# A change to a kernel

A Trainium2 kernel in raw Bass. Each change is traced through the code before it is run; then its result is given, and at the end why.

## The inputs

From the reference program:

~~~python
kernel_name = 'mk_gnn_ffn_d1_gnn_r8_639efb'
_drawn_inputs = setup_inputs
def setup_inputs(seed: int=0):
    np.random.seed(seed)
    _w = jnp.asarray
    def _rec_inputs():
        import jax
        import jax.numpy as jnp
        _gk = jax.random.key(seed)
        x = -0.000202 + 1 * jax.random.normal(jax.random.fold_in(_gk, 1), (6250, 256), jnp.float32)
        src = jax.random.randint(jax.random.fold_in(_gk, 2), (100000,), 0, 6250, jnp.int32)
        dst = jax.random.randint(jax.random.fold_in(_gk, 3), (100000,), 0, 6250, jnp.int32)
        _o = jnp.argsort(dst, stable=True)
        src = src[_o]
        dst = dst[_o]
        return (x, src, dst)
    x, src, dst = _rec_inputs()
    def _L0_gnn_setup():
        import jax, jax.numpy as jnp
        import numpy as np
        N_NODES = 3125
        N_EDGES = 50000
        D = 256
        key = jax.random.key(seed)
        k1, k2, k3, k4, k5 = jax.random.split(key, 5)
        feat = jax.random.normal(k1, (N_NODES, D), dtype=jnp.float32)
        src = jax.random.randint(k2, (N_EDGES,), 0, N_NODES, dtype=jnp.int32)
        dst = jax.random.randint(k3, (N_EDGES,), 0, N_NODES, dtype=jnp.int32)
        a = float(np.sqrt(6.0 / (D + D)))
        W1 = jax.random.uniform(k4, (D, D), minval=-a, maxval=a, dtype=jnp.float32)
        W2 = jax.random.uniform(k5, (D, D), minval=-a, maxval=a, dtype=jnp.float32)
        b = jnp.zeros((D,), dtype=jnp.float32)
        return {'feat': feat, 'W1': W1, 'W2': W2, 'b': b, 'src': src, 'dst': dst}
    _L0_gnn_all = _L0_gnn_setup()
    _L0_gnn_in = {k: v for k, v in _L0_gnn_all.items() if k in ('W1', 'W2', 'b')}
    del _L0_gnn_all
    def _L0_ffn_setup():
        import jax, jax.numpy as jnp
        import numpy as np
        C = 256
        HID = 1024
        E = 8
        TEMP = 1.0
        key = jax.random.key(seed)
        ks = jax.random.split(key, 7)
        x = jax.random.normal(ks[0], (8, 2048, C), dtype=jnp.float32)
        W1 = jax.random.normal(ks[1], (C, HID), dtype=jnp.float32) * 0.02
        b1 = jnp.zeros((HID,), dtype=jnp.float32)
        Wg = jax.random.normal(ks[2], (HID, E), dtype=jnp.float32) * 0.02
        bg = jnp.zeros((E,), dtype=jnp.float32)
        Wd = jax.random.normal(ks[3], (E, HID, C), dtype=jnp.float32) * 0.02
        bd = jnp.zeros((E, C), dtype=jnp.float32)
        return {'x': x, 'W1': W1, 'b1': b1, 'Wg': Wg, 'bg': bg, 'Wd': Wd, 'bd': bd}
    _L0_ffn_all = _L0_ffn_setup()
    _L0_ffn_in = {k: v for k, v in _L0_ffn_all.items() if k in ('W1', 'b1', 'Wg', 'bg', 'Wd', 'bd')}
    del _L0_ffn_all
    return {'x': x, 'src': src, 'dst': dst, 'L0_gnn_W1': _L0_gnn_in['W1'], 'L0_gnn_W2': _L0_gnn_in['W2'], 'L0_gnn_b': _L0_gnn_in['b'], 'L0_ffn_W1': _L0_ffn_in['W1'], 'L0_ffn_b1': _L0_ffn_in['b1'], 'L0_ffn_Wg': _L0_ffn_in['Wg'], 'L0_ffn_bg': _L0_ffn_in['bg'], 'L0_ffn_Wd': _L0_ffn_in['Wd'], 'L0_ffn_bd': _L0_ffn_in['bd']}
def setup_inputs(seed=0):
    import zlib
    import numpy as np
    out = dict(_drawn_inputs(seed))
    spreads = {'L0_gnn_b': (0.0, 0.8),
     'L0_ffn_b1': (0.0, 0.567),
     'L0_ffn_bg': (0.0, 0.394),
     'L0_ffn_bd': (0.0, 0.562)}
    factors = {'L0_gnn_W2': 3.847, 'L0_ffn_Wg': 2.843, 'L0_ffn_Wd': 3.247}
    for name, (base, spread) in spreads.items():
        noise = np.random.default_rng([zlib.crc32(name.encode()), seed]).standard_normal(out[name].shape)
        drawn = base * np.exp(spread * noise) if base else spread * noise
        out[name] = jnp.asarray(drawn.astype(out[name].dtype))
    for name, factor in factors.items():
        out[name] = (out[name] * factor).astype(out[name].dtype)
    return out
~~~

## The kernel

This version passes the check below. Parts that the changes do not touch are left out, as marked.

~~~python
from contextlib import ExitStack
import concourse.bass as bass
from concourse import mybir
F32 = mybir.dt.float32
BF16 = mybir.dt.bfloat16
F16 = mybir.dt.float16
I32 = mybir.dt.int32
ALU = mybir.AluOpType
ACT = mybir.ActivationFunctionType
AX = mybir.AxisListType
P = 128
N = 6250
D = 256
NE = 100000
HID = 1024
EX = 8
KD = D // P
KH = HID // P
NT = (N + P - 1) // P
# ... lines 20 to 23 left out
ET = 4
GE = ET * P
NG = -(-NE // GE)
NET = NG * ET
WIN = 64
PER = 4
NI = NG // PER
LATE = 2
assert NI == NT and NI * PER == NG
# ... lines 33 to 40 left out
HT = NET // HC
NJ = (N + EX * (P - 1)) // P
UN = 4
WC = 4
WI = EX * KH // WC
assert NJ % UN == 0
EPS = 1e-5
# ... lines 48 to 53 stand in the diff
    def __call__(self, ins):
        ins.then_inc(self.sem, 1)
        self.k += 1
        self.eng.wait_ge(self.sem, self.base + self.k)
    def at(self, base):
# ... lines 59 to 61 left out
def build(nc, x, src, dst, gnn_w1, gnn_w2, gnn_b, w1, b1, wg, bg, wd, bd, out):
    ctx = ExitStack()
    with ctx:
        ctx.enter_context(nc.allow_non_contiguous_dma("small transposed bias loads"))
        def sb(name, shape, dt=F32):
            return ctx.enter_context(nc.sbuf_tensor(name, shape, dt))
        def bank(name):
            return ctx.enter_context(nc.psum_tensor(name, [P, 512], F32))
        def sem(name):
            return ctx.enter_context(nc.semaphore(name))
        g_dram = nc.dram_tensor("g_scratch", (NT * P, 2 * D), F16, kind="Internal").ap()
        tok_dram = nc.dram_tensor("tok_scratch", (NT * P, 2 * D), F32, kind="Internal").ap()
        accT = sb("accT", [P, KD, ACCW])
        big = sb("big", [P, EX * KH * D])
        wd_sb = big[:, :].rearrange("p (e c n) -> p (e c) n", e=EX, c=KH)
        xs = big[:, 0:NT * D].rearrange("p (t d) -> p t d", d=D)
        slow_oh = big[:, 0:ET * SW // 2].bitcast(F16).rearrange("p (j w) -> p j w", j=ET)
        slow_iota = big[:, ET * SW:ET * SW + SW]
# ... lines 80 to 84 left out
        WORK = PER * ET * D + 2 * KH * P
        arena = sb("arena", [P, WORK + KD * HID + 2 * KD * D + 2 * KD * P])
        work = arena[:, 0:WORK]
        rows = work[:, 0:PER * ET * D].rearrange("p (s d) -> p s d", s=PER)
# ... lines 89 to 100 stand in the diff
        b1_sb = sb("b1_sb", [P, KH])
        wg_sb = sb("wg_sb", [P, KH, EX])
        bg_sb = sb("bg_sb", [P, EX])
        src_idx = sb("src_idx", [P, NET], I32)
        dstf = sb("dstf", [P, NET + ET])
        cnt_row = sb("cnt_row", [1, ACCW], BF16)
        cnt_t = sb("cnt_t", [1, P])
        rel = sb("rel", [P, NET + ET])
        acc0 = accT[:, 0, :]
        acc1 = accT[:, 1, :]
        nat = lambda k: work[0:BR, k * NB * P:(k + 1) * NB * P]
# ... lines 112 to 115 left out
        bins_hi = arena[:, 0:2 * (NHI * HT // 2)].bitcast(BF16).rearrange("p (s b t) -> p s b t", s=2, t=HT)
# ... lines 117 to 124 left out
        iota_f = sb("iota_f", [P, P])
        lo_c = sb("lo_c", [P, HT], BF16)
        hi_c = sb("hi_c", [P, HT], BF16)
        lim_i = sb("lim_i", [P, NG], I32)
        limf = sb("limf", [P, NG])
        basef = sb("basef", [P, NG])
        base_i = sb("base_i", [1, NG], I32)
        flag_i = sb("flag_i", [1, 1], I32)
        small = sb("small", [P, 8])
        idx = sb("idx", [P, PER, ET], I32)
        ones_f = sb("ones_f", [P, 1], F16)
        woh = sb("woh", [P, 2, ET, WIN], F16)
# ... lines 137 to 149 left out
        lT = sb("lT", [P, 2 * KD, P])
# ... lines 151 to 165 left out
        logits = sb("logits", [P, NT, EX])
# ... lines 167 to 172 left out
        ident_h = sb("ident_h", [P, P], F16)
        bd_sb = acc1[:, 0:EX * D]
        w1h = acc1[:, EX * D:EX * D + KD * HID].bitcast(F16).rearrange("p (a k n) -> p a k n", a=2, k=KD)
        hf = acc1[:, EX * D + KD * HID:EX * D + KD * HID + 2 * KH * P].rearrange("p (b n) -> p b n", b=2)
        bigh = big[:, :].bitcast(F16)
        xTh = xT[:, :, :, :].rearrange("p b k n -> p b (k n)").bitcast(F16)\
            .rearrange("p b (q n) -> p b q n", q=2 * KD)
        LE = NT * EX
        carved = [0]
        def carve(n, dt=F32):
            at = carved[0]
            carved[0] += n
            assert carved[0] <= ACCW
            return acc0[:, at:at + n] if dt == F32 else acc0[:, at:at + n].bitcast(dt)
        te_view = lambda a: a.rearrange("p (t e) -> p t e", e=EX)
        et_view = lambda a: a.rearrange("p (e t) -> p e t", e=EX)
        ra, rb, oneh = te_view(carve(LE)), te_view(carve(LE)), te_view(carve(LE))
        oneh_h = sb("oneh_h", [P, NT, EX], BF16)
        tot, cum, keep = et_view(carve(LE)), et_view(carve(LE)), et_view(carve(LE))
        mx, prob, pos, plo, phi, valid = (carve(NT) for _ in range(6))
# ... lines 193 to 198 stand in the diff
        te_i = carve(EX, I32)
        one8 = sb("one8", [P, EX])
        zeros_h = sb("zeros_h", [P, P], BF16)
# ... lines 202 to 209 stand in the diff
        gring = sb("gring", [P, UN], I32)
        sring = sb("sring", [P, UN], I32)
        trow = [rows[:, s, 0:2 * D] for s in range(UN)]
        trow_h = [rows_h[:, s, 2 * D:4 * D] for s in range(UN)]
        obuf = [rows[:, s, 2 * D:3 * D] for s in range(UN)]
        yb = rows[:, 0, 3 * D:4 * D]
        bkA = [bank("bkA0"), bank("bkA1")]
        bkC = bank("bkC")
        bkT = bank("bkT")
        bkE = bank("bkE")
        bkH = [bank("bkH0"), bank("bkH1")]
        bkL = bank("bkL")
        bkT2 = (bkT, bkL)
        bkY = (bkE, bkC)
        segc = [b[0:1, KD * WIN:(KD + 1) * WIN] for b in bkA]
        segp = [b[:, 0:KD * WIN].rearrange("p (h w) -> p h w", h=KD) for b in bkA]
        pads_set = sem("pads_set"); edges_in = sem("edges_in"); x_in = sem("x_in"); weights_in = sem("weights_in")
        consts = sem("consts"); pool_own = sem("pool_own"); dve_own = sem("dve_own")
        nat_ready = sem("nat_ready"); tables_t = sem("tables_t"); tables_read = sem("tables_read")
        centred = sem("centred")
        sums_done = sem("sums_done"); mean_ready = sem("mean_ready"); ssq_done = sem("ssq_done"); scales = sem("scales")
        hist_oh = sem("hist_oh"); hist_used = sem("hist_used"); hist_in = sem("hist_in")
        deg_read = sem("deg_read"); slow_own = sem("slow_own"); act_own = sem("act_own"); hist_own = sem("hist_own"); edge_own = sem("edge_own")
        g_hi_dve = sem("g_hi_dve"); g_hi = sem("g_hi"); g_lo = sem("g_lo"); g_stored = [sem(f"g_stored{s}") for s in range(3)]; acc_zero = sem("acc_zero")
        dst_ready = sem("dst_ready"); base_bc = sem("base_bc"); viol_ready = sem("viol_ready"); viol_sum = sem("viol_sum")
        flag_ready = sem("flag_ready")
        slow_idx = sem("slow_idx"); slow_landed = sem("slow_landed"); slow_oh_ready = sem("slow_oh_ready")
        slow_sum = sem("slow_sum"); slow_added = sem("slow_added")
        idx_in = [sem(f"idx_in{s}") for s in range(PER)]
        landed = [sem(f"landed{s}") for s in range(PER)]
        oh_ready = sem("oh_ready"); seg_done = sem("seg_done"); seg_added = sem("seg_added")
        xt_in = sem("xt_in"); fu_ready = sem("fu_ready"); fu_t = sem("fu_t"); l_ready = sem("l_ready")
        e_done = sem("e_done"); e_ready = sem("e_ready"); ss_ready = sem("ss_ready"); nrm_ready = sem("nrm_ready"); var_ready = sem("var_ready"); sd_ready = sem("sd_ready"); roots = sem("roots"); x2_ready = sem("x2_ready")
        xn_ready = sem("xn_ready"); xn_t = sem("xn_t"); xt_ready = sem("xt_ready")
# ... lines 244 to 250 stand in the diff
        stored = [sem(f"stored{s}") for s in range(UN)]
        t2_done = sem("t2_done"); t2_read = sem("t2_read"); h2_done = sem("h2_done"); gelu2 = sem("gelu2")
        row_ready = sem("row_ready"); norm_hi = sem("norm_hi"); max_ready = sem("max_ready"); max_sum = sem("max_sum")
        scales_set = sem("scales_set"); wd_max = sem("wd_max"); wd_split = sem("wd_split"); w1_hi = sem("w1_hi")
        w1_split = sem("w1_split"); h_hi = sem("h_hi"); h_split = sem("h_split")
        y_done = sem("y_done"); y_read = sem("y_read"); o_ready = sem("o_ready"); slots_used = sem("slots_used")
        ticks = sem("ticks")
        def wait_count(eng, s, value):
            eng.wait_ge(s, value)
            if not isinstance(value, int):
                eng.sem_inc(ticks, 1)
        block = ctx.enter_context(nc.Block())
        STORES = [len(range(q, NT // GC, 3)) for q in range(3)]
# ... lines 264 to 267 left out
        def edge_loop(eng, body, at_wd1=None):
            for i in range(SEG1):
                body(i)
            if at_wd1 is None:
                with eng.Fori(SEG1, NI) as i:
                    body(i)
            else:
                with eng.Fori(SEG1, WD1) as i:
                    body(i)
# ... lines 277 to 282 stand in the diff
            for k, e in enumerate((src, dst)):
                full = (NB - 1) * BR
                sp.dma_start(nat_i[k][:, 0:NB - 1, :],
                             e[0:full * P].rearrange("(b p c) -> p b c", p=BR, c=P)).then_inc(edges_in, 16)
# ... lines 287 to 297 left out
            for c in range(7):
                sp.wait_ge(g_lo, c + 1)
                sp.dma_start(g_dram[GC * c * P:GC * (c + 1) * P, :].rearrange("(t p) d -> p t d", p=P),
# ... lines 301 to 303 left out
            with sp.If(general != 0):
                with sp.Fori(0, NG) as n:
                    sp.wait_ge(slow_sum, n * NSW + 1)
                    sp.dma_start(idx[:, 0, :], src_idx[:, bass.ds(n * ET, ET)]).then_inc(slow_idx, 16)
                sp.wait_ge(slow_landed, NG * ET * 16)
            for s in range(PER):
                sp.dma_start(idx[:, s, :], src_idx[:, s * ET:(s + 1) * ET]).then_inc(idx_in[s], 16)
# ... lines 311 to 315 left out
            def ahead(i, last):
                for s in range(PER):
                    if not last:
                        sp.wait_ge(landed[s], (i + 1) * (ET * 16))
                        sp.dma_start(idx[:, s, :], src_idx[:, bass.ds((i + 1) * (PER * ET) + s * ET, ET)])\
# ... lines 321 to 323 left out
            def store(i):
                if isinstance(i, int) and i < LATE:
# ... lines 326 to 333 left out
            with sp.Fori(SEG1, SEG1 + WI) as i:
                at = bass.ds((i - SEG1) * WC, WC)
                sp.dma_start(wd_sb[:, at, :], wd_chunks[:, at, :]).then_inc(wd_in, 16)
# ... lines 337 to 347 left out
            sp.wait_ge(slots_ready, 1)
# ... lines 349 to 362 left out
        def _(pool):
            own = Chain(pool, pool_own)
# ... lines 365 to 369 left out
            own(pool.memset(ident[:, :], 0.0))
# ... lines 371 to 373 left out
            own(pool.memset(row0[:, :], 0.0))
            pool.memset(row0[0:1, :], 1.0).then_inc(consts, 1)
            pool.iota(lim_i[:, :], pattern=[[P, NI], [0, PER]], base=-P * (LATE - 1), channel_multiplier=0)\
                .then_inc(consts, 1)
            pool.iota(tid_i[:, :], pattern=[[P, NT]], base=1, channel_multiplier=1).then_inc(consts, 1)
            pool.iota(rank8_i[:, :], pattern=[[-1, EX]], base=EX, channel_multiplier=0).then_inc(consts, 1)
            own(pool.memset(upper[:, :], 1.0))
# ... lines 381 to 399 left out
            with pool.If(general != 0):
                with pool.Fori(0, NG) as n:
                    wait_count(pool, slow_idx, (n + 1) * 16)
                    wait_count(pool, slow_sum, n * NSW + 1)
                    for j in range(ET):
                        gather(0, j, slow_landed)
                wait_count(pool, slow_sum, NG * NSW + 1)
            def body(i):
                for s in range(PER):
                    wait_count(pool, idx_in[s], (i + 1) * 16)
                    if not (isinstance(i, int) and i == 0):
                        wait_count(pool, seg_done, i * PER + s - (PER - 1))
                    for j in range(ET):
# ... lines 413 to 419 left out
            wait_count(pool, scales_set, 1)
            w1_scaled = hf.rearrange("p b n -> p (b n)")
            pool.tensor_scalar(w1_scaled, w1_flat, scale[:, 1:2], None, ALU.mult).then_inc(w1_hi, 1)
            wait_count(pool, w1_hi, 1)
# ... lines 424 to 429 stand in the diff
                pool.indirect_dma_start(trow[s], None, tok_dram[:, :],
                                        bass.IndirectOffsetOnAxis(gring[:, s:s + 1], 0)).then_inc(tok_in[s], 16)
            def scatter(u, s):
                wait_count(pool, si_in[s], (u + 1) * 16)
# ... lines 434 to 438 left out
            with pool.Fori(1, NJ // UN) as u:
# ... lines 440 to 442 left out
            for s in range(UN):
                scatter(NJ // UN - 1, s)
            for s in range(UN):
                wait_count(pool, stored[s], 16 * (NJ // UN))
        @block.scalar
        def _(act):
# ... lines 449 to 470 left out
            for c in range(NT // GC):
                if c >= 3:
                    act.wait_ge(g_stored[c % 3], 16 * (c // 3))
                for q in range(GC - 1):
                    t = c * GC + q
# ... lines 476 to 478 left out
            for dst_t, src_t in (
                (gw_sb[:, 0:KD, :], gnn_w1.rearrange("(k p) n -> p k n", p=P)),
                (gw_sb[:, KD:2 * KD, :], gnn_w2.rearrange("(k p) n -> p k n", p=P)),
# ... lines 482 to 484 left out
                (wg_sb[:, :, :], wg.rearrange("(c p) e -> p c e", p=P)),
# ... lines 486 to 488 left out
            def tile_head(t, first=False):
                act.wait_ge(xt_in, (t + 1) * 16)
                if not first:
                    act.wait_ge(fu_t, t)
                at = bass.ds(t, 1)
# ... lines 494 to 507 stand in the diff
                act.wait_ge(e_ready, t + 1)
                act.activation(sqj[:, :], emb2[:, :], ACT.Square, accum_out=ss[:, :]).then_inc(ss_ready, 1)
                act.wait_ge(ss_ready, t + 1)
                act.activation(nrm[:, :], ss[:, :], ACT.Sqrt).then_inc(nrm_ready, 1)
# ... lines 512 to 514 left out
                act.activation(xT[:, 0, :, :], bkL[:, 0:D].rearrange("p (k n) -> p k n", k=KD), ACT.Copy)\
# ... lines 516 to 519 left out
            def body(i):
                if isinstance(i, int) and i < LATE:
                    return
                t = i - LATE
                if not (isinstance(t, int) and t == 0):
                    tile_gelu(t - 1, isinstance(t, int) and t == 1)
                tile_norms(t)
                tile_head(t + 1)
            edge_loop(act, body)
            tile_norms(NT - 2)
            tile_head(NT - 1)
# ... lines 531 to 537 stand in the diff
                act.wait_ge(t2_done, j + 1)
                act.activation(xTh[:, s % 2, :, :], bkT2[s % 2][:, :].rearrange("p (q n) -> p q n", q=2 * KD), ACT.Copy)\
                    .then_inc(t2_read, 1)
            def gelu_tile(j, s, first):
                for b in (0, 1):
                    hb = (bkH if s % 2 == 0 else bkA)[b]
# ... lines 544 to 546 left out
                    for c in range(4 * b, 4 * b + 4):
                        ins = act.activation(hf[:, s % 2, c * P:(c + 1) * P], hb[:, (c % 4) * P:(c % 4 + 1) * P],
                                             ACT.Gelu, bias=b1_sb[:, c:c + 1], scale=inv[:, 0:1])
# ... lines 550 to 558 left out
            with act.Fori(1, NJ // UN - 1) as u:
                steps(u, False, False)
            steps(NJ // UN - 1, False, True)
        @block.vector
        def _(dve):
            own = Chain(dve, dve_own)
            dve.wait_ge(consts, 13)
            dve.tensor_copy(iota_f[:, :], iota_i[:, 0:P])
            dve.tensor_copy(ident_h[:, :], ident[:, :])
# ... lines 568 to 573 stand in the diff
            own(dve.tensor_scalar(part_i, hist_i, 7, None, ALU.arith_shift_right))
            own(dve.tensor_copy(hist_hi, part_i))
            dve.wait_ge(edges_in, 6 * 16)
            for k in (0, 1):
                dve.tensor_copy(nat_f[k], nat_i[k]).then_inc(nat_ready, 1)
            H = 4 * BR
            def table(banks, k, out_t, least):
                dve.wait_ge(tables_t, k + 1)
                dve.tensor_scalar(out_t[:, 0:H], banks[0][:, 0:H], least, None, ALU.max)
                own(dve.tensor_scalar(out_t[:, H:NET], banks[1][:, 0:NET - H], least, None, ALU.max))
            table((bkT, bkE), 0, src_idx, 0.0)
            table(bkH, 1, dstf, -1.0)
            dve.memset(rel[:, NET:NET + ET], -FAR)
            dve.sem_inc(dst_ready, 1)
            dve.wait_ge(base_bc, 1)
            own(dve.tensor_copy(basef[:, :], bkL[:, 0:NG]))
# ... lines 590 to 592 left out
            def hist_chunk(c, half):
                chunk_own.at(c * HIST_OWN)
                chunk_own(dve.tensor_copy(lo_c[:, :], hist_lo[:, bass.ds(c * HT, HT)]))
                chunk_own(dve.tensor_copy(hi_c[:, :], hist_hi[:, bass.ds(c * HT, HT)]))
                for q in range(NHI):
                    dve.tensor_scalar(bins_hi[:, half, q, :], hi_c[:, :], float(q), None, ALU.is_equal)
                dve.wait_ge(hist_used, c + 1)
                for q in range(NLO):
                    ins = dve.tensor_scalar(bins_lo[:, q, :], lo_c[:, :], float(q), None, ALU.is_equal)
                ins.then_inc(hist_oh, 1)
                at, d = bass.ds(c * HT, HT), dstf[:, bass.ds(c * HT, HT)]
                rc, v, v2 = rel[:, at], viol[:, at], viol2[:, at]
                chunk_own(dve.tensor_tensor(rc.rearrange("p (n j) -> p n j", j=ET), d.rearrange("p (n j) -> p n j", j=ET),
                                            basef[:, bass.ds(c * (HT // ET), HT // ET)].unsqueeze(2)
                                            .to_broadcast([P, HT // ET, ET]), ALU.subtract))
                chunk_own(dve.tensor_scalar(v, rc, 0.0, None, ALU.is_lt))
                chunk_own(dve.scalar_tensor_tensor(v2, rc, float(WIN), v, ALU.is_ge, ALU.add))
# ... lines 610 to 614 left out
            dve.tensor_tensor(viol2[:, 0:NG], basef[:, :], limf[:, :], ALU.is_lt)
            own(dve.tensor_reduce(small[:, 0:1], viol, AX.X, ALU.add))
            dve.wait_ge(hist_used, HC + 1)
            own(dve.tensor_scalar(deg[:, :], bkC[:, 0:NT], 1.0, None, ALU.max))
            dve.wait_ge(ssq_done, 1)
            own(dve.tensor_scalar(ssq[:, :], ssq[:, :], 1.0 / D, EPS, ALU.mult, ALU.add))
            dve.sem_inc(deg_read, 1)
            dve.wait_ge(roots, 1)
            dve.reciprocal(rs[:, :], deg[:, :])
            own(dve.reciprocal(rstd[:, :], ssq[:, :]))
            own(dve.tensor_tensor(gsc[:, :], rs[:, :], rstd[:, :], ALU.mult))
            own(dve.tensor_scalar(gsc[:, :], gsc[:, :], GS, None, ALU.mult))
            dve.sem_inc(scales, 1)
            dve.tensor_tensor(nb[:, :], nmean[:, :], rstd[:, :], ALU.mult)
            own(dve.tensor_scalar(deg[:, :], deg[:, :], GS, None, ALU.mult))
# ... lines 630 to 632 left out
            own(dve.tensor_reduce(small[:, 1:2], viol2[:, 0:NG], AX.X, ALU.add))
            dve.tensor_tensor(small[:, 2:3], small[:, 0:1], small[:, 1:2], ALU.add).then_inc(viol_ready, 1)
# ... lines 635 to 682 left out
            def windows(n, slot2):
                dve.tensor_tensor(woh[:, slot2, :, :], iota_f[:, 0:WIN].unsqueeze(1).to_broadcast([P, ET, WIN]),
                                  rel[:, bass.ds(n * ET, ET)].unsqueeze(2).to_broadcast([P, ET, WIN]),
                                  ALU.is_equal).then_inc(oh_ready, 1)
            def accumulate(n, s):
# ... lines 688 to 693 left out
                dve.sem_inc(seg_added, 1)
            loop_own = Chain(dve, edge_own)
            def piece0(t, first):
# ... lines 697 to 704 left out
                dve.tensor_tensor(lT[:, KD:2 * KD, :], fT, g, ALU.mult).then_inc(l_ready, 1)
                dve.wait_ge(l_ready, t + 1)
            def piece1(t, first):
                dve.wait_ge(e_done, t + 1)
                loop_own(dve.tensor_scalar(reff[:, :], bkE[:, D:D + 1], 0.5, reffs[:, bass.ds(t, 1)], ALU.is_gt, ALU.mult))
                loop_own(dve.scalar_tensor_tensor(emb[:, :], bkE[:, 0:D], reff[:, :], gb_sb[:, :], ALU.mult, ALU.add))
                if not first:
                    dve.wait_ge(xn_t, t)
                dve.scalar_tensor_tensor(emb2[:, :], emb[:, :], 0.01, emb[:, :], ALU.mult, ALU.max)\
                    .then_inc(e_ready, 1)
            def piece2(t, first):
# ... lines 716 to 721 left out
                dve.scalar_tensor_tensor(x2, emb2[:, :], rn[:, :], xin[:, :], ALU.mult, ALU.add).then_inc(x2_ready, 1)
# ... lines 723 to 728 left out
                xn, parts = emb2[:, :], xcat[:, D:2 * D].bitcast(F16)
                dve.tensor_scalar(xn, x2, mv[:, 0:1], rstd2[:, :], ALU.subtract, ALU.mult).then_inc(xn_ready, 1)
                dve.wait_ge(xn_ready, t + 1)
                dve.tensor_scalar(parts[:, 0:D], xn, GS, None, ALU.mult).then_inc(norm_hi, 1)
# ... lines 733 to 735 left out
            def piece3(t, first):
                if not first:
                    dve.wait_ge(lg_done, t)
                    dve.tensor_tensor(logits[:, bass.ds(t - 1, 1), :], bkC[:, 0:EX].unsqueeze(1),
                                      bg_sb[:, :].unsqueeze(1), ALU.add).then_inc(lg_read, 1)
            PIECES = (piece0, piece1, piece2, piece3)
            OWN_EDGE, OWN_TILE = PER, 6
            def body(i):
                tile = not (isinstance(i, int) and i < LATE)
                loop_own.at(i * OWN_EDGE + (i - LATE) * OWN_TILE if tile else i * OWN_EDGE)
                for s in range(PER):
                    n = i * PER + s
                    if not (isinstance(i, int) and n == 0):
# ... lines 749 to 751 left out
                    if tile:
                        PIECES[s](i - LATE, isinstance(i, int) and i == LATE)
# ... lines 754 to 758 left out
            def set_scales():
# ... lines 760 to 766 left out
                own(dve.tensor_scalar(bound[:, 0:3], bkT[:, 0:3], 1e-30, None, ALU.max))
                own(dve.scalar_tensor_tensor(bound[:, 3:4], bound[:, 1:2], float(D), bound[:, 2:3], ALU.mult, ALU.add))
                own(dve.tensor_scalar(pow2[:, :].bitcast(I32), bound[:, :].bitcast(I32), 0x7F800000, None,
                                      ALU.bitwise_and))
                own(dve.reciprocal(scale[:, :], pow2[:, :]))
                own(dve.tensor_scalar(scale[:, :], scale[:, :], 2.0 ** 14, None, ALU.mult))
                dve.tensor_scalar(inv[:, 0:1], pow2[:, 1:2], 2.0 ** -14 / GS, None, ALU.mult)
                own(dve.tensor_scalar(inv[:, 1:2], pow2[:, 0:1], 2.0 ** -28, None, ALU.mult))
                own(dve.tensor_scalar(inv[:, 1:2], inv[:, 1:2], pow2[:, 3:4], None, ALU.mult))
# ... lines 776 to 778 left out
            def wd_split_piece(i):
# ... lines 780 to 782 left out
                wd_own.at(q * WD_OWN)
                wd_own(dve.tensor_scalar(wtmp_h[:, :, 0, :], rows4, scale[:, 0:1], None, ALU.mult))
                wd_own(dve.scalar_tensor_tensor(wtmp_h[:, :, 1, :], rows4, scale[:, 0:1], wtmp_h[:, :, 0, :], ALU.mult,
                                                ALU.subtract))
# ... lines 787 to 798 left out
            with dve.Fori(WD1 + WI, NI) as i:
                body(i)
            loop_own.at(NI * OWN_EDGE + (NI - LATE) * OWN_TILE)
            piece0(NT - 2, False)
# ... lines 803 to 810 stand in the diff
            loop_own(dve.tensor_tensor(logits[:, NT - 1, :], bkC[:, 0:EX], bg_sb[:, :], ALU.add))
            r = loop_own
            by_e = lambda a: a[:, :].unsqueeze(2).to_broadcast([P, NT, EX])
            by_t = lambda a: a[:, :].unsqueeze(1).to_broadcast([P, NT, EX])
            dve.memset(keep[:, :, 1:NT], 1.0)
            dve.memset(keep[:, :, 0:1], 0.0)
            r(dve.tensor_reduce(mx[:, :], logits[:, :, :], AX.X, ALU.max))
# ... lines 818 to 824 stand in the diff
            r(dve.tensor_tensor(oneh[:, :, :], by_e(mx), by_t(rank8), ALU.is_equal))
            r(dve.tensor_scalar(valid[:, :], tid[:, :], float(N), None, ALU.is_le))
            r(dve.tensor_tensor(oneh[:, :, :], oneh[:, :, :], by_e(valid), ALU.mult))
            dve.tensor_copy(oneh_h[:, :, :], oneh[:, :, :]).then_inc(oneh_ready, 1)
            dve.wait_ge(ranks, 1)
            r(dve.tensor_copy(tot[:, :, :], bkE[:, 0:LE].rearrange("p (t e) -> p e t", e=EX)))
            r(dve.tensor_tensor_scan(cum[:, :, :].rearrange("p e t -> p (e t)"),
                                     keep[:, :, :].rearrange("p e t -> p (e t)"),
                                     tot[:, :, :].rearrange("p e t -> p (e t)"), 0.0, ALU.mult, ALU.add))
            r(dve.tensor_scalar(te[:, :], cum[:, :, NT - 1], float(P - 1), None, ALU.add))
# ... lines 835 to 837 left out
            r(dve.tensor_tensor_scan(tinc[:, :], one8[:, :], te[:, :], 0.0, ALU.mult, ALU.add))
            r(dve.tensor_tensor(tstart[:, :], tinc[:, :], te[:, :], ALU.subtract))
            r(dve.tensor_scalar(tstart[:, :], tstart[:, :], float(P), None, ALU.mult))
            r(dve.tensor_tensor(cum[:, :, :], cum[:, :, :], tot[:, :, :], ALU.subtract))
            r(dve.tensor_tensor(cum[:, :, :], cum[:, :, :], tstart[:, :].unsqueeze(2).to_broadcast([P, EX, NT]), ALU.add))
            r(dve.tensor_tensor(rb[:, :, :], bkT[:, 0:LE].rearrange("p (t e) -> p t e", e=EX),
                                cum[:, :, :].rearrange("p e t -> p t e"), ALU.add))
            r(dve.tensor_tensor(rb[:, :, :], rb[:, :, :], oneh[:, :, :], ALU.mult))
            r(dve.tensor_reduce(pos[:, :], rb[:, :, :], AX.X, ALU.add))
            r(dve.tensor_scalar(valid[:, :], valid[:, :], -1.0, FAR, ALU.add, ALU.mult))
            r(dve.tensor_tensor(pos[:, :], pos[:, :], valid[:, :], ALU.add))
            r(dve.tensor_copy(pos_i[:, :], pos[:, :]))
            dve.tensor_scalar(plo_i[:, :], pos_i[:, :], P - 1, None, ALU.bitwise_and)
# ... lines 851 to 871 stand in the diff
            r(dve.tensor_copy(sidx[:, :], sidf[:, :]))
            dve.sem_inc(slots_ready, 1)
            dve.wait_ge(bd_in, 16)
            def split(u, s, first):
                j = u * UN + s
                for b in (0, 1):
                    half = slice(b * (KH * P // 2), (b + 1) * (KH * P // 2))
# ... lines 879 to 884 left out
                    dve.scalar_tensor_tensor(lo, hf[:, s % 2, half], scale[:, 3:4], hi, ALU.mult, ALU.subtract)\
                        .then_inc(h_split, 1)
            def finish(u, s):
                j = u * UN + s
                e = dve.value_load(jexp_i[0:1, bass.ds(j, 1)], min_val=0, max_val=EX - 1)
                dve.wait_ge(y_done, j + 1)
                if not (isinstance(j, int) and j == 0):
                    dve.wait_ge(o_ready, j)
                dve.scalar_tensor_tensor(yb, bkY[s % 2][:, 0:D], inv[:, 1:2], bd_sb[:, bass.ds(e * D, D)], ALU.mult,
                                         ALU.add).then_inc(y_read, 1)
                dve.wait_ge(y_read, j + 1)
                if not (isinstance(u, int) and u == 0):
                    dve.wait_ge(stored[s], u * 16)
                dve.scalar_tensor_tensor(obuf[s], yb, slot[:, 1, bass.ds(j, 1)], trow[s][:, 0:D], ALU.mult, ALU.add)\
# ... lines 899 to 908 left out
            with dve.Fori(2, NJ // UN) as u:
                steps(u, False)
            finish(NJ // UN - 1, UN - 1)
        @block.tensor
        def _(pe):
            mm, tr = pe.matmul, pe.transpose
            pe.wait_ge(consts, 13)
            for k, banks in enumerate(((bkT, bkE), bkH)):
                pe.wait_ge(nat_ready, k + 1)
                for b in range(NB):
                    o = banks[b // 4][:, (b % 4) * BR:(b % 4 + 1) * BR]
# ... lines 920 to 922 left out
            mm(bkL[:, 0:NG], row0[:, :], dstf[:, 0:NET:ET], start=True, stop=True).then_inc(base_bc, 1)
            mm(bkC[:, 0:NHI], zeros_h[:, :], zeros_h[:, 0:NHI], start=True, stop=True).then_inc(hist_used, 1)
            with pe.Fori(0, HC // 2) as c:
                for half in (0, 1):
                    pe.wait_ge(hist_oh, 2 * c + half + 1)
                    for t in range(HT):
                        ins = mm(bkC[:, 0:NHI], bins_lo[:, :, t], bins_hi[:, half, :, t], start=False, stop=False,
# ... lines 930 to 932 left out
            mm(bkL[:, D:D + 1], ones[:, :], small[:, 2:3], start=True, stop=True).then_inc(viol_sum, 1)
            pe.wait_ge(flag_ready, 1)
            general = pe.value_load(flag_i[0:1, 0:1], min_val=0, max_val=1)
            with pe.If(general != 0):
                pe.sem_inc(slow_sum, 1)
                with pe.Fori(0, NG) as n:
                    wait_count(pe, slow_landed, (n + 1) * (ET * 16))
                    with pe.Fori(0, NSW) as w:
                        pe.wait_ge(slow_oh_ready, n * NSW + w + 1)
                        pe.wait_ge(slow_added, n * NSW + w + 1)
                        for h in range(KD):
                            for j in range(ET):
                                for a in (0, 1):
                                    at = (2 * j + a) * D + h * P
                                    mm(bkA[h][:, :], rows_h[:, 0, at:at + P], slow_oh[:, j, :], start=j + a == 0,
                                       stop=j + a == ET)
                        for j in range(ET):
                            ins = mm(bkC[0:1, :], ones_f[:, :], slow_oh[:, j, :], start=j == 0, stop=j == ET - 1)
                        ins.then_inc(slow_sum, 1)
                pe.wait_ge(slow_added, NG * NSW + 1)
            pe.wait_ge(weights_in, 7 * 16)
            def segment(i, s):
                n = i * PER + s
                pe.wait_ge(landed[s], (i + 1) * (ET * 16))
                pe.wait_ge(oh_ready, n + 1)
                if not (isinstance(n, int) and n < 2):
                    pe.wait_ge(seg_added, n - 1)
                for h in range(KD):
                    for j in range(ET):
                        for a in (0, 1):
                            at = (2 * j + a) * D + h * P
                            mm(segp[s % 2][:, h, :], rows_h[:, s, at:at + P], woh[:, s % 2, j, :], start=j + a == 0,
                               stop=j + a == ET)
# ... lines 966 to 977 stand in the diff
                if not first:
                    pe.wait_ge(l_ready, t)
                for a in range(2):
                    for k in range(KD):
                        q = a * KD + k
                        ins = tr(bkT[:, q * P:(q + 1) * P], fu[:, a, k * P:(k + 1) * P], ident[:, :])
                ins.then_inc(fu_t, 1)
            def embed(t, first):
# ... lines 986 to 988 left out
                mm(bkE[:, D:D + 1], cnt_t[:, :], ones[0:1, 0:1], start=True, stop=True)
                for q in range(2 * KD):
                    ins = mm(bkE[:, 0:D], lT[:, q, :], gw_sb[:, q, :], start=q == 0, stop=q == 2 * KD - 1)
                ins.then_inc(e_done, 1)
            def transpose_xn(t, first):
# ... lines 994 to 996 left out
                for k in range(KD):
                    ins = tr(bkL[:, k * P:(k + 1) * P], emb2[:, k * P:(k + 1) * P], ident[:, :])
                ins.then_inc(xn_t, 1)
            def hidden_bank(out_bank, b):
                for q in range(4):
                    c = 4 * b + q
                    for k in range(KD):
# ... lines 1004 to 1015 stand in the diff
                t = i - LATE
                segment(i, 0)
                if tile:
                    transpose_fu(t, first)
                    if not first:
                        hidden(t - 1)
# ... lines 1022 to 1025 left out
                if tile and not first:
                    gates(t - 1)
# ... lines 1028 to 1030 left out
            def sum_maxima():
                pe.wait_ge(max_ready, 1)
                mm(bkT[:, 0:3], ones[:, :], wsum[:, 0:3], start=True, stop=True).then_inc(max_sum, 1)
                pe.wait_ge(scales_set, 1)
            edge_loop(pe, body, sum_maxima)
            transpose_fu(NT - 2, False)
            embed(NT - 2, False)
# ... lines 1038 to 1058 stand in the diff
            pe.wait_ge(w1_split, 1)
            def transpose_tok(u, s, first):
                j = u * UN + s
                pe.wait_ge(tok_in[s], (u + 1) * 16)
                if not first:
                    pe.wait_ge(t2_read, j - 1)
                for q in range(2 * KD):
                    ins = mm(bkT2[s % 2][:, q * P:(q + 1) * P], trow_h[s][:, q * P:(q + 1) * P], ident_h[:, :],
                             start=True, stop=True)
                ins.then_inc(t2_done, 1)
            def hidden2(u, s, first):
# ... lines 1070 to 1073 left out
                for b in (0, 1):
                    for q in range(4):
                        c = 4 * b + q
                        for n, (k, wpart, xpart) in enumerate((k, wp, xp) for k in range(KD) for wp, xp in PRODUCTS):
                            ins = mm((bkH, bkA)[s % 2][b][:, q * P:(q + 1) * P], w1h[:, wpart, k, c * P:(c + 1) * P],
                                     xTh[:, s % 2, xpart * KD + k, :], start=n == 0, stop=n == KD * len(PRODUCTS) - 1)
                    ins.then_inc(h2_done, 1)
            def expert(u, s, first):
                j = u * UN + s
                e = pe.value_load(jexp_i[0:1, bass.ds(j, 1)], min_val=0, max_val=EX - 1)
# ... lines 1084 to 1086 left out
                for c in range(KH):
                    for n, (hpart, wpart) in enumerate(PRODUCTS):
                        ins = mm(bkY[s % 2][:, 0:D], hs[:, s % 2, hpart, c * P:(c + 1) * P],
                                 bigh[:, bass.ds(e * (2 * KH * D) + (2 * c + wpart) * D, D)],
                                 start=c + n == 0, stop=c == KH - 1 and n == len(PRODUCTS) - 1)
# ... lines 1092 to 1105 left out
            with pe.Fori(1, NJ // UN - 1) as u:
                steps(u, False, False)
            steps(NJ // UN - 1, False, True)
            expert(NJ // UN - 1, UN - 1, False)
# ... lines 1110 to 1126 left out
~~~

## The check

Each version is built for the chip and then run in the instruction-level simulator with its race detector on. The run must end, and the outputs must be finite and agree with the reference within bounds. A version can fail by a data race, a semaphore race, a deadlock, NaN or inf, wrong values, a read of memory that it has not written, or a refusal by the build. The simulator fills memory that was never written with NaN and refuses most reads of bytes that still belong to an earlier tile.

## Change 1, to the kernel above

~~~diff
--- before.py
+++ after.py
@@ -48,6 +48,7 @@
 FAR = 100000.0
 GS = 2048.0
 GC = 7
+PS = 1024.0
 class Chain:
     def __init__(self, eng, sem):
         self.eng, self.sem, self.base, self.k = eng, sem, 0, 0
@@ -89,12 +90,14 @@
         rows_h = rows.bitcast(F16)
         gout = work[:, 0:3 * GC * D].bitcast(F16).rearrange("p (r t a d) -> p r t a d", r=3, t=GC, a=2)
         hT = work[:, PER * ET * D:PER * ET * D + KH * P].rearrange("p (c n) -> p c n", c=KH)
+        hT_last = work[:, PER * ET * D + KH * P:].rearrange("p (c n) -> p c n", c=KH)
         wtmp = work[:, PER * ET * D + KH * P:]
         wtmp_h = wtmp.bitcast(F16).rearrange("p (c a n) -> p c a n", c=WC, a=2)
         hs = work[:, PER * ET * D:].bitcast(F16).rearrange("p (b a n) -> p b a n", b=2, a=2)
         w1_sb = arena[:, WORK:WORK + KD * HID].rearrange("p (k n) -> p k n", k=KD)
         AT = WORK + KD * HID
         gw_sb = arena[:, AT:AT + 2 * KD * D].rearrange("p (k n) -> p k n", k=2 * KD)
+        gw_flat = arena[:, AT:AT + 2 * KD * D]
         AT += 2 * KD * D
         xT = arena[:, AT:AT + 2 * KD * P].rearrange("p (b k n) -> p b k n", b=2, k=KD)
         gb_sb = sb("gb_sb", [P, D])
@@ -193,6 +196,7 @@
         pos_i, plo_i = carve(NT, I32), carve(NT, I32)
         tid_i = sb("tid_i", [P, NT], I32)
         tid = sb("tid", [P, NT])
+        vals = sb("vals", [P, NT, 4], F16)
         rank8_i = sb("rank8_i", [P, EX], I32)
         rank8 = sb("rank8", [P, EX])
         te, tinc, tstart = carve(EX), carve(EX), carve(EX)
@@ -202,8 +206,17 @@
         jx = carve(NJ * EX)[0:1, :].rearrange("p (j e) -> p j e", e=EX)
         jexp = carve(NJ)[0:1, :]
         jexp_i = carve(NJ, I32)[0:1, :]
-        ploh = carve(2 * P).rearrange("p (b n) -> p b n", b=2)
-        phoh = carve(4 * NJ).rearrange("p (b a j) -> p b a j", b=2, a=2)
+        SC = 4 * GC
+        lo_oh = [carve(SC * P // 2).bitcast(F16).rearrange("p (t n) -> p t n", n=P),
+                 acc1[:, EX * D + KD * HID:EX * D + KD * HID + (NT - SC) * P // 2].bitcast(F16)
+                 .rearrange("p (t n) -> p t n", n=P)]
+        lo_at = lambda t: (lo_oh[0], t) if t < SC else (lo_oh[1], t - SC)
+        PC = 4
+        hi_view = lambda a, q: a[:, q * (GC * NJ // 2):(q + 1) * (GC * NJ // 2)].bitcast(F16)\
+            .rearrange("p (t j) -> p t j", t=GC)
+        hi_own = carve((NT // GC - PC) * GC * NJ // 2)
+        hi_oh = [hi_view(gw_flat, c) for c in range(PC)] + [hi_view(hi_own, c) for c in range(NT // GC - PC)]
+        hi_val = work[:, 0:NT * 4 * NJ // 2].bitcast(F16).rearrange("p (t a j) -> p t a j", t=NT, a=4)
         slot = carve(2 * NJ).rearrange("p (a j) -> p a j", a=2)
         gidx, sidx = carve(NJ, I32), carve(NJ, I32)
         sidf = carve(NJ)
@@ -244,7 +257,8 @@
         h_done = [sem("h_done0"), sem("h_done1")]; gelu_done = sem("gelu_done")
         lg_done = sem("lg_done"); lg_read = sem("lg_read"); tok_stored = sem("tok_stored"); wd_in = sem("wd_in"); bd_in = sem("bd_in")
         exp_in = sem("exp_in"); exp_done = sem("exp_done"); oneh_ready = sem("oneh_ready"); ranks = sem("ranks")
-        pm_oh = sem("pm_oh"); pm_used = sem("pm_used"); slots_ready = sem("slots_ready")
+        hi_ready = sem("hi_ready"); lo_ready = sem("lo_ready"); val_pool = sem("val_pool"); val_dve = sem("val_dve")
+        pm_used = sem("pm_used"); slots_ready = sem("slots_ready")
         gi_in = [sem(f"gi_in{s}") for s in range(UN)]
         si_in = [sem(f"si_in{s}") for s in range(UN)]
         tok_in = [sem(f"tok_in{s}") for s in range(UN)]
@@ -277,6 +291,10 @@
                 at_wd1()
                 with eng.Fori(WD1, NI) as i:
                     body(i)
+        def times_values(eng, c):
+            ts = slice(c * GC, (c + 1) * GC)
+            return eng.tensor_tensor(hi_val[:, ts, :, :], hi_oh[c].unsqueeze(2).to_broadcast([P, GC, 4, NJ]),
+                                     vals[:, ts, :].unsqueeze(3).to_broadcast([P, GC, 4, NJ]), ALU.mult)
         @block.sync
         def _(sp):
             sp.wait_ge(pads_set, 4)
@@ -424,6 +442,9 @@
             pool.tensor_copy(w1_parts[:, 0, :], w1_scaled).then_inc(w1_hi, 1)
             wait_count(pool, w1_hi, 2)
             pool.tensor_tensor(w1_parts[:, 1, :], w1_scaled, w1_parts[:, 0, :], ALU.subtract).then_inc(w1_split, 1)
+            for c in range(PC):
+                wait_count(pool, hi_ready, c + 1)
+                times_values(pool, c).then_inc(val_pool, 1)
             wait_count(pool, tok_stored, NT * 16)
             def fetch(u, s):
                 wait_count(pool, gi_in[s], (u + 1) * 16)
@@ -494,14 +515,14 @@
                 act.activation(fu[:, 0, :], xin[:, :], ACT.Identity, bias=nb[:, at], scale=rstd[:, at])
                 act.activation(fu[:, 1, :], xin[:, :], ACT.Identity, bias=usb[:, at], scale=usc[:, at])\
                     .then_inc(fu_ready, 1)
-            def tile_gelu(t, first):
-                if not first:
+            def tile_gelu(t, first, banks=bkH, out_t=hT):
+                if not first and out_t is hT:
                     act.wait_ge(lg_done, t)
                 for c in range(KH):
                     b = c // 4
                     if c % 4 == 0:
                         act.wait_ge(h_done[b], t + 1)
-                    ins = act.activation(hT[:, c, :], bkH[b][:, (c % 4) * P:(c % 4 + 1) * P], ACT.Gelu,
+                    ins = act.activation(out_t[:, c, :], banks[b][:, (c % 4) * P:(c % 4 + 1) * P], ACT.Gelu,
                                          bias=b1_sb[:, c:c + 1])
                 ins.then_inc(gelu_done, 1)
             def tile_norms(t):
@@ -531,7 +552,7 @@
             tile_gelu(NT - 3, False)
             tile_norms(NT - 1)
             tile_gelu(NT - 2, False)
-            tile_gelu(NT - 1, False)
+            tile_gelu(NT - 1, False, bkA, hT_last)
             act.wait_ge(exp_in, 1)
             act.activation(ra[:, :, :], ra[:, :, :], ACT.Exp).then_inc(exp_done, 1)
             def t_copy(j, s):
@@ -568,6 +589,8 @@
             dve.tensor_copy(limf[:, :], lim_i[:, :])
             dve.tensor_copy(tid[:, :], tid_i[:, :])
             dve.tensor_copy(rank8[:, :], rank8_i[:, :])
+            own(dve.tensor_copy(vals[:, :, 0], tid_i[:, :]))
+            dve.tensor_tensor(vals[:, :, 1], tid[:, :], vals[:, :, 0], ALU.subtract)
             dve.wait_ge(hist_in, 2 * 16)
             own(dve.tensor_scalar(part_i, hist_i, P - 1, None, ALU.bitwise_and))
             own(dve.tensor_copy(hist_lo, part_i))
@@ -803,8 +826,8 @@
             piece1(NT - 2, False)
             piece2(NT - 2, False)
             piece0(NT - 1, False)
+            piece1(NT - 1, False)
             piece3(NT - 2, False)
-            piece1(NT - 1, False)
             piece2(NT - 1, False)
             piece3(NT - 1, False)
             dve.wait_ge(lg_done, NT)
@@ -818,7 +841,9 @@
             dve.tensor_tensor(ra[:, :, :], logits[:, :, :], by_e(mx), ALU.subtract).then_inc(exp_in, 1)
             dve.wait_ge(exp_done, 1)
             r(dve.tensor_reduce(mx[:, :], ra[:, :, :], AX.X, ALU.add))
-            dve.reciprocal(prob[:, :], mx[:, :])
+            r(dve.reciprocal(prob[:, :], mx[:, :]))
+            r(dve.tensor_scalar(vals[:, :, 2], prob[:, :], PS, None, ALU.mult))
+            dve.scalar_tensor_tensor(vals[:, :, 3], prob[:, :], PS, vals[:, :, 2], ALU.mult, ALU.subtract)
             r(dve.tensor_scalar(rb[:, :, :], ra[:, :, :], 1.0, None, ALU.is_ge))
             r(dve.tensor_tensor(rb[:, :, :], rb[:, :, :], by_t(rank8), ALU.mult))
             r(dve.tensor_reduce(mx[:, :], rb[:, :, :], AX.X, ALU.max))
@@ -851,21 +876,29 @@
             r(dve.tensor_scalar(pos_i[:, :], pos_i[:, :], 7, None, ALU.arith_shift_right))
             dve.tensor_copy(plo[:, :], plo_i[:, :])
             r(dve.tensor_copy(phi[:, :], pos_i[:, :]))
-            for t in range(NT):
-                if t >= 2:
-                    dve.wait_ge(pm_used, t - 1)
-                dve.tensor_scalar(ploh[:, t % 2, :], iota_f[:, :], plo[:, t:t + 1], None, ALU.is_equal)
-                dve.tensor_scalar(phoh[:, t % 2, 0, :], iota_f[:, 0:NJ], phi[:, t:t + 1], tid[:, t:t + 1],
-                                  ALU.is_equal, ALU.mult)
-                dve.tensor_scalar(phoh[:, t % 2, 1, :], iota_f[:, 0:NJ], phi[:, t:t + 1], prob[:, t:t + 1],
-                                  ALU.is_equal, ALU.mult).then_inc(pm_oh, 1)
+            def high_bits(c):
+                return dve.tensor_tensor(hi_oh[c], iota_f[:, 0:NJ].unsqueeze(1).to_broadcast([P, GC, NJ]),
+                                         phi[:, c * GC:(c + 1) * GC].unsqueeze(2).to_broadcast([P, GC, NJ]), ALU.is_equal)
+            for c in range(PC):
+                high_bits(c).then_inc(hi_ready, 1)
+            for c in range(NT // GC):
+                part, at = lo_at(c * GC)
+                dve.tensor_tensor(part[:, at:at + GC, :], iota_f[:, :].unsqueeze(1).to_broadcast([P, GC, P]),
+                                  plo[:, c * GC:(c + 1) * GC].unsqueeze(2).to_broadcast([P, GC, P]), ALU.is_equal)\
+                    .then_inc(lo_ready, 1)
+            for c in range(PC, NT // GC):
+                r(high_bits(c))
+                times_values(dve, c).then_inc(val_dve, 1)
             iota_j = iota_f[0:1, 0:NJ].unsqueeze(2).to_broadcast([1, NJ, EX])
             r(dve.tensor_tensor(jx[:, :, :], iota_j, tinc[0:1, :].unsqueeze(1).to_broadcast([1, NJ, EX]), ALU.is_ge))
             r(dve.tensor_reduce(jexp[:, :], jx[:, :, :], AX.X, ALU.add))
             r(dve.tensor_scalar(jexp[:, :], jexp[:, :], float(EX - 1), None, ALU.min))
             r(dve.tensor_copy(jexp_i[:, :], jexp[:, :]))
-            dve.wait_ge(pm_used, NT)
-            r(dve.tensor_copy(slot[:, :, :], bkC[:, 0:2 * NJ].rearrange("p (a j) -> p a j", a=2)))
+            dve.wait_ge(pm_used, 1)
+            parts = bkC[:, 0:4 * NJ].rearrange("p (a h j) -> p a h j", a=2, h=2)
+            r(dve.tensor_copy(slot[:, :, :], parts[:, :, 0, :]))
+            r(dve.tensor_tensor(slot[:, :, :], slot[:, :, :], parts[:, :, 1, :], ALU.add))
+            dve.tensor_scalar(slot[:, 1, :], slot[:, 1, :], 1.0 / PS, None, ALU.mult)
             r(dve.tensor_scalar(gidx[:, :], slot[:, 0, :], -1.0, 0.0, ALU.add, ALU.max))
             r(dve.tensor_scalar(sidf[:, :], slot[:, 0, :], 0.5, float(2 * N), ALU.is_lt, ALU.mult))
             r(dve.scalar_tensor_tensor(sidf[:, :], slot[:, 0, :], -1.0, sidf[:, :], ALU.add, ALU.add))
@@ -966,12 +999,12 @@
                 for j in range(ET):
                     ins = mm(segc[s % 2], ones_f[:, :], woh[:, s % 2, j, :], start=j == 0, stop=j == ET - 1)
                 ins.then_inc(seg_done, 1)
-            def gates(t):
+            def gates(t, hid=hT):
                 pe.wait_ge(gelu_done, t + 1)
                 if not (isinstance(t, int) and t == 0):
                     pe.wait_ge(lg_read, t)
                 for c in range(KH):
-                    ins = mm(bkC[:, 0:EX], hT[:, c, :], wg_sb[:, c, :], start=c == 0, stop=c == KH - 1)
+                    ins = mm(bkC[:, 0:EX], hid[:, c, :], wg_sb[:, c, :], start=c == 0, stop=c == KH - 1)
                 ins.then_inc(lg_done, 1)
             def transpose_fu(t, first):
                 pe.wait_ge(fu_ready, t + 1)
@@ -1004,12 +1037,12 @@
                         ins = mm(out_bank[:, q * P:(q + 1) * P], w1_sb[:, k, c * P:(c + 1) * P], xT[:, 0, k, :],
                                  start=k == 0, stop=k == KD - 1)
                 return ins
-            def hidden(t):
+            def hidden(t, banks=bkH):
                 pe.wait_ge(xt_ready, t + 1)
-                if not (isinstance(t, int) and t == 0):
+                if banks is bkH and not (isinstance(t, int) and t == 0):
                     pe.wait_ge(gelu_done, t)
                 for b in (0, 1):
-                    hidden_bank(bkH[b], b).then_inc(h_done[b], 1)
+                    hidden_bank(banks[b], b).then_inc(h_done[b], 1)
             def body(i):
                 tile = not (isinstance(i, int) and i < LATE)
                 first = isinstance(i, int) and i == LATE
@@ -1038,21 +1071,30 @@
             hidden(NT - 3)
             transpose_xn(NT - 2, False)
             transpose_fu(NT - 1, False)
-            gates(NT - 3)
             embed(NT - 1, False)
             hidden(NT - 2)
+            gates(NT - 3)
             transpose_xn(NT - 1, False)
+            pe.wait_ge(seg_added, NG)
+            hidden(NT - 1, bkA)
             gates(NT - 2)
-            hidden(NT - 1)
-            gates(NT - 1)
+            gates(NT - 1, hT_last)
             pe.wait_ge(oneh_ready, 1)
             flat = oneh_h[:, :, :].rearrange("p t e -> p (t e)")
             mm(bkT[:, 0:LE], upper[:, :], flat, start=True, stop=True)
             mm(bkE[:, 0:LE], ones_h[:, :], flat, start=True, stop=True).then_inc(ranks, 1)
             for t in range(NT):
-                pe.wait_ge(pm_oh, t + 1)
-                mm(bkC[:, 0:2 * NJ], ploh[:, t % 2, :], phoh[:, t % 2, :, :].rearrange("p a j -> p (a j)"),
-                   start=t == 0, stop=t == NT - 1).then_inc(pm_used, 1)
+                if t % GC == 0:
+                    c = t // GC
+                    pe.wait_ge(lo_ready, c + 1)
+                    if c < PC:
+                        pe.wait_ge(val_pool, c + 1)
+                    else:
+                        pe.wait_ge(val_dve, c - PC + 1)
+                part, at = lo_at(t)
+                ins = mm(bkC[:, 0:4 * NJ], part[:, at, :], hi_val[:, t, :, :].rearrange("p a j -> p (a j)"),
+                         start=t == 0, stop=t == NT - 1)
+            ins.then_inc(pm_used, 1)
             PRODUCTS = ((0, 0), (0, 1), (1, 0))
             pe.wait_ge(slots_ready, 1)
             pe.wait_ge(wd_split, WI * 3)
~~~

### Trace

1. Hunks in order.
- `PS = 1024.0`.
- `hT_last` aliases `wtmp`; `gw_flat` aliases `gw_sb`.
- New `vals` [P, 49, 4] F16.
- `ploh`/`phoh` give way to `lo_oh` (acc0, and acc1 over `hf`), `hi_oh` (`gw_flat`, `hi_own`), `hi_val` (in `work`).
- Semaphores `hi_ready`, `lo_ready`, `val_pool`, `val_dve` replace `pm_oh`.
- `times_values` helper.
- Pool runs it for c = 0..3.
- `tile_gelu` takes banks and output; the last tile uses `bkA`, `hT_last`.
- DVE writes `vals[:, :, 0:2]` early.
- `piece1(NT-1)` moves ahead of `piece3(NT-2)`.
- DVE writes `vals[:, :, 2:4]`.
- One-hots are built in chunks; `slot` is summed from four parts of `bkC`.
- `gates`, `hidden` parameterised; PE tail reordered; slot matmuls 4·NJ wide.

2. Numbers. NT = 49, NJ = (6250 + 1016)//128 = 56, GC = 7, SC = 28. WORK = 4096 + 2048 = 6144 words.
- `hi_val`: 49·4·56/2 = 5488 words of `work`. It covers `rows` (0..4096), `hT` (4096..5120) and `hT_last` (5120..5488).
- `hi_oh[0..3]`: 4·196 = 784 words, inside the 1024 of `gw_flat`.
- `lo_oh[1]`: 21·64 = 1344 words, inside the 2048 of `hf`.
- Carving: 6·392 + 6·49 + 98 + 32 + 448 + 112 = 3336, plus 1792 + 588 + 112 + 112 + 56 = 5996 words. The definition of ACCW is left out; acc1 already holds 2048·3 = 6144 words, so 5996 fits.
- `bkC[:, 0:224]` fits one bank.

3. Does the tail order deadlock? PE: `embed(48)`, `hidden(47)`, `gates(46)`, `transpose_xn(48)`, `hidden(48,bkA)`, `gates(47)`, `gates(48)`.
- `embed(48)` needs l_ready 49 from `piece0(48)`, which DVE reaches after `piece2(47)`; its other waits are left out.
- `hidden(47)` needs gelu_done ≥ 47 from `tile_gelu(46)`, which needs lg_done ≥ 46 from `gates(45)` in the loop and h_done 47 from `hidden(46)`, issued earlier.
- `piece1(48)` needs e_done 49 and xn_t 48, both earlier on PE. It raises e_ready 49 for `tile_norms(48)`.
- `gates(46)` needs lg_read ≥ 46 from `piece3(46)` in the last loop trip (i = 48, t = 46). It gives lg_done 47; `piece3(47)` gives lg_read 47.
- `tile_gelu(47)` follows `tile_norms(48)`, and needs lg_done 47. `gates(47)` gives lg_done 48, `piece3(48)` gives lg_read 48, `gates(48)` gives 49.
Every wait has an earlier producer, so there is no cycle.

4. `bkA` and `xT`. PE writes `bkA` after `pe.wait_ge(seg_added, NG)`, so all 196 DVE reads of `segp`/`segc` are done. `xT[:, 0]` for tile 48 is rewritten after xn_t 49, attached to `transpose_xn(48)`, which follows `hidden(47)` on PE. The Trainium skill, "PSUM — Partial Sum Buffer", states that matmuls start and complete in program order. h_done reaches 48 at `hidden(47)` and 49 at `hidden(48)`, matching `t + 1`. `hidden2` rewrites `bkA` after `gates(48)` waited gelu_done 49.

5. `hT_last` over `wtmp`. Is ACT's write ordered after the DVE's use of `wtmp` in `wd_split_piece`? ACT waits h_done 49; PE issued that after `seg_added ≥ 196`, raised by DVE in `accumulate` in the loop `Fori(WD1 + WI, NI)` that follows the split loop. Lines 787 to 798, which finish the split, are left out. The dropped `lg_done` wait guarded `hT`, which this call no longer writes.

6. `vals[:, :, 0:2]`. The read of `vals[:, :, 0]` is closed by `own(...)`. That wait also stands behind the unchained `tensor_copy(tid, tid_i)`, two instructions earlier on the DVE's strict FIFO. Ids run to 6272; F16 spacing above 4096 is 4, so the remainder is at most 2 in size, and both parts are exact. The subtract is followed by chained instructions long before Pool reads it.

7. Chain count. The new `r(...)` calls sit after `loop_own.at(NI*OWN_EDGE + ...)` in static code, where `k` counts itself. The extra early `own` is in static code too; `hist_chunk` uses `chunk_own`. Pieces contribute the same increments in either order.

8. `vals[:, :, 2:4]`. prob lies in [1/8, 1], so prob·1024 ≤ 1024 is finite in F16; the remainder keeps about 22 bits. `vals[:, :, 3]` is unchained, but the next line is `r(dve.tensor_scalar(rb...))`, and Pool waits for `hi_ready`, incremented by later DVE instructions.

9. `hi_oh[0..3]` over `gw_sb`. The last reader is `embed(48)`; DVE waited `e_done ≥ 49` in `piece1`. `phi` is written under `r`, and `plo` just before it, so both are behind that wait. Pool reads `hi_oh[c]` after `hi_ready ≥ c+1`. All Pool operands are SBUF with at most three free dims, a float multiply on F16.

10. `hi_val` writes over old contents. Pool chunks 0..3 cover words 0..3136 of `rows`, DVE chunks 4..6 cover 3136..5488. Last readers are PE `segment` and `gates(47/48)`; DVE passed `wait_ge(lg_done, NT)` before any `hi_ready`. Later writers: `fetch` writes `trow` after `gi_in`, which sync issues after `slots_ready` (detail left out); DVE raises that after `pm_used ≥ 1`, attached to the last matmul. `hs` and `obuf` are written by DVE after the same wait. Pool's chunks write disjoint ranges.

11. `lo_oh[1]` over `hf`. Pool uses `hf` as `w1_scaled`, last read by the subtract that increments `w1_split`. Does DVE's write follow it? Chunks 4..6 of the `lo_ready` loop write `lo_oh[1]`. The waits printed on DVE before them are `lg_done`, `exp_done`, `ranks` and its own chain. None comes from Pool. `val_pool` is waited on by PE only, inside the slot loop, after `ranks`. `pe.wait_ge(w1_split, 1)` comes after `slots_ready`, too late to help.

12. An indirect route? Pool's program: edge-loop gathers, lines 413 to 419 left out, `wait_count(pool, scales_set, 1)`, then the three `hf` instructions. `pool.tensor_scalar(w1_scaled, ...)` is therefore issued after Pool's last gather. DVE and PE learn of Pool only through `landed`, which counts those gathers, issued earlier. No printed semaphore carries `w1_hi` or `w1_split` to DVE before the `lo_oh[1]` write. So Pool's write of `hf[0:1344]` and its two reads are unordered against DVE's writes at t = 28..48. In time Pool is probably long finished, yet nothing orders the pair. DVE lines 754 to 758 and, in the tail, 835 to 837 are left out; in the passing version DVE's tail never wrote `hf`, and the diff adds no such wait.

13. Slot sums. Each slot has at most one token, so each part is exact; invalid tokens get negative `phi` and match nothing. `start=t == 0` follows DVE's read of `bkC` through `lo_ready`. The unchained scale of `slot[:, 1]` touches bytes disjoint from the next reads of `slot[:, 0]` and precedes chained lines. ACT rewrites `hf` after `slots_ready`.

14. Weighing. Space, counts and values close; no deadlock appears. The open item is the DVE write of `lo_oh[1]` against Pool's accesses to `w1_scaled` in the same acc1 bytes, with no ordering wait in the printed lines. The race detector is expected to report a data race there.

Verdict before the run: it fails with a data race (chance of passing: 22 in 100).

### Result

The version failed with a data race.

~~~text
RaceCondition: Single-core race (core 0)
WRITE(accT) without proper synchronization with prior op READ(accT) which is Pool instruction #815, but this WRITE is only synchronized with Pool instructions through #28.
Prior Instruction I-623 :  PL TensorTensor wait:S[w1_hi]>=2 out=[dt.float16@accT_set+19456:[[26624, 128], [1, 2048]]] in=[dt.float32@accT_set+10752:[[13312, 128], [1, 2048]], dt.float16@accT_set+17408:[[26624, 128], [1, 2048]]] op=AluOpType.subtract  update:S[w1_split]++1
Current Instruction I-3626 : DVE TensorTensor out=[dt.float16@accT_set+21504:[[26624, 128], [1, 896]]] in=[dt.float32@iota_f_set:[[128, 128], [0, 7], [1, 128]], dt.float32@accT_set+2527:[[13312, 128], [1, 7], [0, 128]]] op=AluOpType.is_equal  update:S[lo_ready]++1
~~~

## Trying a fix

Steps 11 and 12 found it: I-623 is Pool's `w1_split` subtract reading `hf`, and I-3626 is the DVE's fifth `lo_ready` chunk, the first in `lo_oh[1]`. The DVE needs Pool's completion before that write; `w1_split` already carries it, so one wait ahead of the loop suffices.

~~~diff
--- before.py
+++ after.py
@@ -882,4 +882,5 @@
             for c in range(PC):
                 high_bits(c).then_inc(hi_ready, 1)
+            dve.wait_ge(w1_split, 1)
             for c in range(NT // GC):
                 part, at = lo_at(c * GC)
~~~

`w1_split` is raised by the last Pool instruction that touches `hf`, and that one follows the `w1_hi` waits, so the write and both reads are behind the new wait. Pool reaches it without needing `hi_ready` or `lo_ready`, so no cycle appears. No space or count changes. The remaining risk is a second race in the reused `work` or `gw_flat` bytes that this one hid; the printed waits appear to cover those. Chance of passing: 84 in 100.

The patched version passed the check.

The run confirms the wait in the simulator; the patched version was not run on a chip. The patch cures the fault but orders more than needed. The first four `lo_ready` chunks fill `lo_oh[0]`, which Pool's `hf` work does not touch, yet they now wait for `w1_split` too, giving up that overlap. The same wait just before the chunk with `c * GC == SC` would order the pair as well.

## Why change 1 failed

The deciding rule comes from the Trainium skill, "Trainium Architecture — The Big Picture": engines are ordered only by semaphores, and unsynchronised access to the same memory is a real hazard.

Before the change DVE wrote no slot one-hots there. `pe.wait_ge(w1_split, 1)` preceded `hidden2`, whose results ScalarE turns into `hf`, likely after waits in left-out lines. On a chip a late Pool would read one-hots as weights; whether the timing allows that was not tried.

The trace in hindsight. Steps 11 and 12 decided it.

Step 12 is false in "learn of Pool only through `landed`": both engines also run `wait_ge(consts, 13)`, which Pool increments, and PE waits on `slow_landed`. These come before the `hf` instructions, so the conclusion stands. Step 11 makes the same slip: its list of printed DVE waits covers only the tail, and "None comes from Pool" misses the earlier `dve.wait_ge(consts, 13)`.

Step 2 inferred ACCW; the message's row of 13312 words for both halves of `accT` gives 6656, above 5996. Steps 3, 4, 5, 10, 12 and 13 rested on left-out lines. The message shows that none of them orders this pair, and the patched version, which differs by one wait, clears steps 3, 4, 5, 10 and 13 in the simulator. The trace named no second fault, and the run showed none.

To carry over. When a change places a new buffer over the bytes of an existing one, list the last reads and writes of those bytes by every engine, under any alias, and find what orders each of them before the first new write of each engine that writes there; between two engines that must be a semaphore path, direct or through other engines. A wait that stands on another engine later in the program does not order that write.
